# A change to a kernel

A Trainium2 kernel in raw Bass. Each change is traced through the code before it is run; then its result is given, and at the end why.

## The inputs

From the reference program:

~~~python
kernel_name = 'mk_decoder_preln_d4_seqx_r8_3357f6'
~~~

The reference program's inputs, by name, type and shape:

~~~text
x: float32 [8, 128, 128]
ctx_1024: float32 [8, 128, 128]
mask_BxSxS2_bf0: bool [8, 128, 128]
L0_attn_Wq: float32 [128, 1024]
L0_attn_Wkv: float32 [128, 64]
L0_attn_null_kv: float32 [64]
L0_attn_Wout: float32 [1024, 128]
L0_xattn_Wk: float32 [128, 128]
L0_xattn_bk: float32 [128]
L0_xattn_Wq: float32 [128, 128]
L0_xattn_bq: float32 [128]
L0_xattn_Wv: float32 [128, 128]
L0_xattn_bv: float32 [128]
L0_xattn_W1: float32 [128, 512]
L0_xattn_b1: float32 [512]
L0_xattn_W2: float32 [512, 128]
L0_xattn_b2: float32 [128]
L0_ffn_w_gate: float32 [512, 128]
L0_ffn_w_up: float32 [512, 128]
L0_ffn_w_down: float32 [128, 512]
L1_attn_in_proj_w: float32 [644, 128]
L1_attn_conv_w: float32 [384, 4]
L1_attn_conv_b: float32 [384]
L1_attn_init_states: float32 [4, 64, 64]
L1_attn_dt_bias: float32 [4]
L1_attn_A_log: float32 [4]
L1_attn_D: float32 [4]
L1_attn_norm_w: float32 [256]
L1_attn_out_proj_w: float32 [128, 256]
L1_xattn_wq_w: float32 [128, 128]
L1_xattn_wq_b: float32 [128]
L1_xattn_wk_w: float32 [128, 128]
L1_xattn_wk_b: float32 [128]
L1_xattn_wv_w: float32 [128, 128]
L1_xattn_wv_b: float32 [128]
L1_xattn_wo_w: float32 [128, 128]
L1_xattn_wo_b: float32 [128]
L1_ffn_router_scale: float32 [128]
L1_ffn_router_w: float32 [128, 8]
L1_ffn_gating_w: float32 [8, 2, 256, 128]
L1_ffn_linear_w: float32 [8, 256, 128]
L1_ffn_per_expert_scale: float32 [8]
L2_attn_Wq: float32 [128, 768]
L2_attn_Wk: float32 [128, 768]
L2_attn_Wv: float32 [128, 1536]
L2_attn_Wg: float32 [128, 1536]
L2_attn_Wo: float32 [1536, 128]
L2_attn_conv_q: float32 [768, 4]
L2_attn_conv_k: float32 [768, 4]
L2_attn_conv_v: float32 [1536, 4]
L2_attn_Wgk: float32 [128, 12]
L2_attn_Wb: float32 [128, 12]
L2_attn_b_b: float32 [12]
L2_attn_A_log: float32 [12]
L2_attn_dt_bias: float32 [12]
L2_attn_g_norm_weight: float32 [128]
L2_xattn_w_q: float32 [128, 128]
L2_xattn_b_q: float32 [128]
L2_xattn_w_k: float32 [128, 128]
L2_xattn_b_k: float32 [128]
L2_xattn_w_v: float32 [128, 128]
L2_xattn_b_v: float32 [128]
L2_xattn_w_o: float32 [128, 128]
L2_xattn_b_o: float32 [128]
L2_ffn_router_w: float32 [64, 128]
L2_ffn_correction_bias: float32 [64]
L2_ffn_up_w: float32 [64, 128, 64]
L2_ffn_down_w: float32 [64, 64, 128]
L2_ffn_shared_up_w: float32 [128, 256]
L2_ffn_shared_down_w: float32 [256, 128]
L3_attn_w_r: float32 [128, 128]
L3_attn_w_k: float32 [128, 128]
L3_attn_w_v: float32 [128, 128]
L3_attn_w_g: float32 [128, 128]
L3_attn_w_o: float32 [128, 128]
L3_attn_time_maa_k: float32 [128]
L3_attn_time_maa_v: float32 [128]
L3_attn_time_maa_r: float32 [128]
L3_attn_time_maa_g: float32 [128]
L3_attn_time_decay: float32 [16]
L3_attn_time_faaaa: float32 [16]
L3_attn_ln_g: float32 [128]
L3_attn_ln_b: float32 [128]
L3_xattn_Wq: float32 [128, 128]
L3_xattn_Wk: float32 [128, 128]
L3_xattn_Wv: float32 [128, 128]
L3_xattn_Wo: float32 [128, 128]
L3_ffn_W1: float32 [8, 128, 512]
L3_ffn_b1: float32 [8, 512]
L3_ffn_W2: float32 [8, 512, 128]
L3_ffn_b2: float32 [8, 128]
L3_ffn_Wr: float32 [128, 8]
L3_ffn_br: float32 [8]
~~~

## The kernel

This version passes the check below. Parts that the changes do not touch are left out, as marked.

~~~python
import numpy as np
import concourse.bass as bass
from concourse import mybir
F32 = mybir.dt.float32
BF16 = mybir.dt.bfloat16
U8 = mybir.dt.uint8
ALU = mybir.AluOpType
ACT = mybir.ActivationFunctionType
X = mybir.AxisListType.X
B, T, D = 8, 128, 128
H, HD = 16, 8
TOK = B * T
# ... lines 13 to 51 left out
        at, rows, cols = self.places[name]
# ... lines 53 to 55 left out
def bc(ap, axis, n):
    a = ap.unsqueeze(axis)
    shape = list(a.shape)
    shape[axis] = n
    return a.to_broadcast(shape)
# ... lines 61 to 172 left out
def multi_query_attention(nc, g, w, st):
    NH, DH, Q = 16, 64, 4
# ... lines 175 to 889 left out
    ternary, rows = TernaryWeights(nc, g, st), QuantisedRows(nc, g, st)
# ... lines 891 to 1141 left out
class GroupedRouter:
    E, G, SCALE = 64, 8, 2.5
    def __init__(self, nc, g, w, st):
# ... lines 1145 to 1147 left out
        self.score, self.biased, self.chosen, self.rest = (st.sb(s, [T, B, E]) for s in ("score", "biased", "chosen", "rest"))
# ... lines 1149 to 1169 left out
    def score_groups(self, dve, half):
        nc, G = self.nc, self.G
        score, biased, chosen, rest = (self.of(t, half) for t in (self.score, self.biased, self.chosen, self.rest))
        top1, top2, count = (self.by_group(t, half) for t in (self.top1, self.top2, self.count))
        g_biased, g_chosen, g_rest = (self.groups(t, half) for t in (self.biased, self.chosen, self.rest))
# ... lines 1175 to 1205 left out
    def choose_experts(self, dve, half):
        nc = self.nc
        biased, rest, best = (self.of(t, half) for t in (self.biased, self.rest, self.best))
# ... lines 1209 to 1211 left out
        for b in range(4):
            nc.vector.match_replace(rest[:, b, :], best[:, b, :], biased[:, b, :], NEG)
        dve.drain()
    def weigh_experts(self, dve, half):
        nc = self.nc
        score, chosen, rest, combine = (self.of(t, half) for t in (self.score, self.chosen, self.rest, self.combine))
        total = self.total[:, 4 * half:4 * half + 4]
        nc.vector.tensor_scalar(chosen, rest, NEG, None, ALU.is_equal)
# ... lines 1220 to 1502 left out
    rows, shift = g.bias_rows, st.sb("shift", [128, E * TILES])
# ... lines 1504 to 1598 left out
    rows = QuantisedRows(nc, g, st)
# ... lines 1600 to 2128 left out
def state_space(nc, g, w, st):
    norm, ahead = Norm(nc, g, st), Norm(nc, g, st, ahead=True)
    NH, DH, DS, TAPS = 4, 64, 64, 4
# ... lines 2132 to 2134 left out
    rows = (128, 128, DS, DS)
# ... lines 2136 to 2146 left out
    names = ("gain_turned", "gain_kept", "proj", "tapped", "convolved", "silu_done", "z_made", "z_kept", "dt_made", "dt_read",
             "abs_ready", "e_ready", "u_ready", "log_ready", "rate_ready", "a_ready", "skip_ready", "staged", "products",
             "decay_ready", "pairs", "summed", "gated", "squared", "rms_ready", "y_turned", "yT_kept", "made", "added")
    (gain_turned, gain_kept, proj, tapped, convolved, silu_done, z_made, z_kept, dt_made, dt_read,
     abs_ready, e_ready, u_ready, log_ready, rate_ready, a_ready, skip_ready, staged, products,
# ... lines 2152 to 2163 left out
    with nc.Block() as block:
# ... lines 2165 to 2168 left out
        def _(pool):
            def stage_decays(n):
                after(pool, products, n - 1)
# ... lines 2172 to 2197 left out
        def _(pe):
# ... lines 2199 to 2213 left out
            def mix(n):
# ... lines 2215 to 2230 left out
                last.then_inc(products, 1)
# ... lines 2232 to 2294 left out
        def _(act):
# ... lines 2296 to 2308 left out
            def exp_decays(n):
                u = n % 2
                act.wait_ge(products, n + 1)
# ... lines 2312 to 2352 left out
        def _(dve):
# ... lines 2354 to 2365 left out
            def weigh_pairs(n):
                u = n % 2
                dve.wait_ge(products, n + 1)
# ... lines 2369 to 2378 left out
                u = n % 2
                if n == 0:
                    dve.wait_ge(z_kept, 4)
                dve.wait_ge(summed, n + 1)
                nc.vector.tensor_tensor(heads(base[:, u, :]), heads(ysum[u][:, 0:DI]), bc(decay0[:, n, :], 2, DH), ALU.mult)
                dve.drain()
                nc.vector.tensor_tensor(base[:, u, :], base[:, u, :], ysum[u][:, DI:2 * DI], ALU.add)
                dve.drain()
                after(dve, y_turned, n - 1)
                after(dve, squared, n - 1)
                nc.vector.tensor_tensor(y[:, u, :], base[:, u, :], z[:, n, :], ALU.mult).then_inc(gated, 1)
            def add(n):
                dve.wait_ge(made, n + 1)
                dve.wait_ge(rms_ready, n + 1)
                nc.vector.scalar_tensor_tensor(g.x[:, n, :], out[:, 0:D], rstd[:, n:n + 1], g.x[:, n, :], ALU.mult,
                                               ALU.add).then_inc(added, 1)
            norm.take_moments(dve, 0)
            norm.take_moments(dve, 1)
            norm.scale(dve, 0)
            norm.scale(dve, 1)
            dve.wait_ge(w.loaded, 16)
            dve.wait_ge(gain_kept, 1)
            for j in range(2):
                nc.vector.tensor_scalar(w["w_out"][:, j * D:(j + 1) * D], w["w_out"][:, j * D:(j + 1) * D], gain[:, j:j + 1],
                                        None, ALU.mult)
            dve.wait_ge(dt_made, 1)
            nc.vector.tensor_tensor(dt[:], rows_of(bank[7][:, 0:B * NH], B), bc(w["dt_bias"], 1, B), ALU.add).then_inc(dt_read, 1)
            dve.drain()
            nc.vector.scalar_tensor_tensor(e[:], dt[:], -1.0, dt[:], ALU.mult, ALU.max).then_inc(abs_ready, 1)
            dve.drain()
            nc.vector.tensor_scalar(dt[:], dt[:], 0.0, None, ALU.max)
            dve.wait_ge(e_ready, 1)
            nc.vector.tensor_scalar(u1[:], e[:], 1.0, None, ALU.add).then_inc(u_ready, 1)
            convolve(0)
            dve.wait_ge(log_ready, 1)
            softplus_tail(nc, dve, e[:], u1[:], log_u[:], fix[:])
            dve.drain()
            nc.vector.tensor_tensor(dt[:], dt[:], e[:], ALU.add)
            dve.drain()
            dve.wait_ge(rate_ready, 1)
            nc.vector.scalar_tensor_tensor(a[:], dt[:], -1.0, bc(rate[:], 1, B), ALU.mult, ALU.mult).then_inc(a_ready, 1)
            for m in range(1, 6):
                convolve(m)
            dve.wait_ge(g.tables.loaded, 16)
            for s in range(B + 3):
                if s < B:
                    weigh_pairs(s)
                if s == 0:
                    convolve(6)
                if 3 <= s:
                    add(s - 3)
                if 1 <= s <= B:
                    gate(s - 1)
                if s == 1:
                    convolve(7)
                if s == B - 1:
                    dve.drain()
                    ahead.take_moments(dve, 0)
                if s == B:
                    norm.await_turned(dve, 1)
                    ahead.scale(dve, 0)
    g.norm_scaled, g.norm_kept = 1, 1
def delta_rule(nc, g, w, st):
    norm, ahead = Norm(nc, g, st), Norm(nc, g, st, ahead=True)
    NH, DK, DV, TAPS, G, NB = 12, 64, 128, 4, 4, 32
    GROUPS = NH // G
    ORDER = (2, 3, 0, 1, 4, 5, 6, 7)
    FIRST = (2, 3, 4, 0, 1, 5, 6, 7)
    bank, banks = g.bank, g.banks
    TILES = [M for M in range(8 * GROUPS) if M < 8 or M % 8 < 4]
    pool_tiles = [M for M in TILES if (M == 2 or M >= 8)]
    dve_tiles = [M for M in TILES if M not in pool_tiles]
    rate, beta, e, u1, log_u, fix = (st.sb(x, [T, B, NH]) for x in ("rate", "beta", "e", "u1", "log_u", "fix"))
    a_rate = st.sb("a_rate", [T, NH])
    c = g.region_a[:, 0:8 * TOK].rearrange("p (m b t) -> p m b t", m=8, b=B)
    spare, at = g.region_b[:, w.tile.shape[1]:], 0
    def from_spare(cols):
        nonlocal at
        at += cols
        return spare[:, at - cols:at]
# ... lines 2459 to 2465 stand in the diff
    rk, coef, unscale, qeps = (st.sb(x, [T, B, G]) for x in ("rk", "coef", "unscale", "qeps"))
    norms, norms_T = st.sb("norms", [T, 4, B, 2]), st.sb("norms_T", [128, 2 * T])
    pick = st.sb("pick", [128, 4, NB])
    AT, PT, R = (st.sb(x, [T, B, G, T]) for x in ("AT", "PT", "R"))
    solve = g.banks[:, 6:8, :].rearrange("p a (t s) -> p (a t) s", s=NB)
    blocks = st.sb("blocks", [128, NB, NB])
    later, dec, mcoef = (st.sb(x, [T, 2, G, T]) for x in ("later", "dec", "mcoef"))
    own_taps = st.sb("own_taps", [128, 3, B, T])
    ssum, rstd = st.sb("ssum", [T, 2, G]), st.sb("rstd", [T, 2, G])
    joined = blocks[:].rearrange("p t s -> p (t s)").rearrange("p (b h s) -> p b h s", b=B, h=G)
    z, yT = later[:, 0, :, :], later[:, 1, :, :]
    osq, y = dec[:, 0, :, :], dec[:, 1, :, :]
    carried = mcoef[:, 0, :, :].rearrange("p h (u s) -> p u h s", u=2)
    names = ("wo_scaled", "made", "beta_in", "beta_kept", "abs_ready", "e_ready", "u_ready", "log_ready", "rates_ready",
# ... lines 2480 to 2486 stand in the diff
    (wo_scaled, made, beta_in, beta_kept, abs_ready, e_ready, u_ready, log_ready, rates_ready,
# ... lines 2488 to 2494 stand in the diff
    def place_of(M):
        return FIRST[M] if M < 8 else ORDER[M % 8]
    def weights_of(M):
        hg, m = M // 8, place_of(M)
        name, j = ("q", 2 * hg + m) if m < 2 else ("k", 2 * hg + m - 2) if m < 4 else ("v", G * hg + m - 4)
        return w["w" + name][:, j * 128:(j + 1) * 128], w["conv_" + name][:, j * TAPS:(j + 1) * TAPS]
    def tile_of(M):
        return c[:, place_of(M), :, :]
    def pair_at(M):
        m = M % 8
        return 2 * (m % 3) if M < 8 else 2 * (m % 2)
    def nth(M):
        return TILES.index(M) + 1
    def value_half(hg, H):
        return c[:, 4 + H // 2, 4 * (H % 2):4 * (H % 2) + 4, :]
    def value_weights(hg, H):
        j = G * hg + H // 2
        return w["wv"][:, j * 128:(j + 1) * 128], w["conv_v"][:, j * TAPS:(j + 1) * TAPS]
    def projected(M):
        return banks[:, pair_at(M):pair_at(M) + 2, :].rearrange("p a (b t) -> p (a b) t", t=T)
    def tap_scratch(M, i):
        if pool_tiles.index(M) % 2 == 0:
            return own_taps[:, i, :, :]
        return (later, dec, mcoef)[i][:].rearrange("p u h t -> p (u h) t")
    def first_squares(m):
        return PT[:, 2 * m:2 * m + 2, :, :].rearrange("p b h t -> p (b h t)")
    def flat(bk):
        return rows_of(bk, G)
    def after(engine, sem, value):
        if value > 0:
            engine.wait_ge(sem, value)
    def tile_read(engine, M):
        engine.wait_ge(tapped, nth(M))
        if M in dve_tiles:
            engine.wait_ge(convolved, dve_tiles.index(M) + 1)
    def tile_done(engine, M):
        if M in dve_tiles:
            engine.wait_ge(convolved, dve_tiles.index(M) + 1)
        else:
            engine.wait_ge(pooled, pool_tiles.index(M) + 1)
    bank_y, bank_out, bank_carry, bank_norm, bank_rates = bank[0], bank[2:5], bank[1], bank[7], bank[6]
    bank_gate, bank_half = bank[4:6], bank[5:7]
    banks_keys = (banks[:, 0:2, :], banks[:, 2:4, :])
    bank_seg, bank_values, bank_join = bank[4:6], bank[6:8], bank[4:6]
    def out_of(k):
        return bank_out[k % B % 3]
    BLOCKS = [slice(NB * b, NB * b + NB) for b in range(4)]
    with nc.Block() as block:
        @block.sync
        def _(sp):
            start_loads(sp, st.loads, [])
        @block.gpsimd
        def _(pool):
            def add_taps(M):
                pool.wait_ge(tapped, nth(M))
                for i in range(3):
                    s = TAPS - 1 - i
                    if i > 0:
                        pool.drain()
                    last = nc.gpsimd.tensor_tensor(tile_of(M)[:, :, s:T], tile_of(M)[:, :, s:T],
                                                   tap_scratch(M, i)[:, :, 0:T - s], ALU.add)
                last.then_inc(pooled, 1)
            def square_tile(M, out):
                pool.wait_ge(silu_ready, nth(M))
                if M >= 8:
                    after(pool, normed, 4 * (M // 8) + M % 8)
                    after(pool, blocks_taken, M // 8)
                tile = tile_of(M).rearrange("p b t -> p (b t)")
                nc.gpsimd.tensor_tensor(out, tile, tile, ALU.mult).then_inc(squared, 1)
            def key_norms(hg, part):
                pool.wait_ge(k_norms_in, hg + 1)
                at = slice(2 * part, 2 * part + 2)
                nc.gpsimd.tensor_tensor(rk[:, at, :], rk[:, at, :], power[:, at, :], ALU.pow).then_inc(rk_ready, 1)
            def stage_decays(k):
                n, u = k % B, k % 2
                heads = slice(G * (k // B), G * (k // B) + G)
                after(pool, seg_made, k - 1)
                if n == 0:
                    pool.wait_ge(rates_ready, 1)
                    after(pool, o_made, k)
# ... lines 2575 to 2595 left out
            nc.gpsimd.memset(half_inverse[0:NB, :, :, NB:64], 0.0).then_inc(zeros_set, 1)
# ... lines 2597 to 2627 left out
        def _(pe):
# ... lines 2629 to 2645 left out
            def project_values(hg, H):
# ... lines 2647 to 2649 left out
                elif H == 1:
                    pe.wait_ge(upper_ready, 4 * hg)
# ... lines 2652 to 2669 left out
            def tile_norms(hg, m):
                if m == 0:
                    pe.wait_ge(pick_set, 1)
                    after(pe, upper_ready, 4 * hg)
# ... lines 2674 to 2676 left out
                for j in range(4):
                    squares = sq if hg else first_squares(m)
                    last = nc.tensor.matmul(bank_norm[BLOCKS[j], 0:2 * T], pick[:, ORDER[m], :], squares[:, 256 * j:256 * j + 256],
# ... lines 2680 to 2716 left out
            def turn_values(k):
# ... lines 2718 to 2726 left out
                after(pe, r_ready, k - 1)
                for h in range(G):
                    last = nc.tensor.transpose(bank_values[u][:, h * DV:(h + 1) * DV], c[:, 4 + h, n, :], g.ident)
                last.then_inc(values_made, 1)
            def join(hg, half):
                if half == 0:
                    pe.wait_ge(lower_ready, hg + 1)
                    pe.wait_ge(gate_kept, B * hg + B)
                for i in range(16):
                    n, h = 4 * half + i // G, i % G
                    q = G * n + h
                    for b in (0, 2):
                        last = nc.tensor.matmul(bank_join[half][BLOCKS[b + 1], NB * i:NB * i + NB],
                                                AT[BLOCKS[b], n, h, BLOCKS[b + 1]], lower_c[BLOCKS[b], :, q],
                                                start=True, stop=True)
                last.then_inc(join_made, 1)
            def corners(hg, half):
                if half == 0:
                    pe.wait_ge(upper_ready, 4 * hg + 2)
                pe.wait_ge(join_kept, 2 * hg + half + 1)
                pe.wait_ge(join_kept_too, 2 * hg + half + 1)
                for i in range(16):
                    n, h = 4 * half + i // G, i % G
                    q = G * n + h
                    for b in (0, 2):
                        last = nc.tensor.matmul(bank_join[half][BLOCKS[b], NB * i:NB * i + NB], joined[BLOCKS[b + 1], n, h, :],
                                                AT[BLOCKS[b + 1], n, h, BLOCKS[b + 1]], start=True, stop=True)
                last.then_inc(corner_made, 1)
                for i in range(16):
                    n, h = 4 * half + i // G, i % G
                    last = nc.tensor.matmul(bank_join[half][BLOCKS[1], NB * i:NB * i + NB], AT[BLOCKS[1], n, h, BLOCKS[1]],
                                            joined[BLOCKS[1], n, h, :], start=True, stop=True)
                last.then_inc(low_made, 1)
            def carry_beside_far_corner(k, carries, corners):
# ... lines 2761 to 2769 left out
                if corners:
                    m = n - 1 if carries else B - 1
                    if m == 0:
                        pe.wait_ge(upper_ready, 4 * hg + 4)
# ... lines 2774 to 2843 left out
                        project(first + B + j)
                    make_gate(first + 2 * j)
                    make_gate(first + 2 * j + 1)
                join(hg, 0)
                join(hg, 1)
                corners(hg, 0)
                corners(hg, 1)
                for s in range(B + 3):
                    k = first + s
                    if s <= B:
                        carry_beside_far_corner(k if s < B else k - 1, s < B, s > 0)
                    if s >= 3:
                        turn_outputs(k - 3)
                    if more and s < B:
                        project_values(hg + 1, s)
                    if 1 <= s <= B:
                        solve_values(k - 1)
                    if more and s in (0, 1, 4, 5):
                        tile_norms(hg + 1, (0, 1, None, None, 2, 3)[s])
                    if more and s in (2, 6):
                        turn_norms(hg + 1, s // 4)
                    if s >= 3:
                        project_out(k - 3)
                    if 1 <= s <= B:
                        outputs(k - 1)
                    if more and s == B + 1:
                        keys(first + B)
                        decays(first + B)
                        turn_values(first + B)
                    if not more and s == B:
                        ahead.turn(pe, 0, bank[5])
        @block.scalar
        def _(act):
            def scale_taps(M):
                hg, m = M // 8, M % 8
                act.wait_ge(proj, nth(M))
                if hg > 0:
                    act.wait_ge(keys_made, B * hg)
                taps = weights_of(M)[1]
                if M in pool_tiles:
                    j = pool_tiles.index(M)
                    after(act, pooled, j - 1)
                    if j % 2 == 1:
                        after(act, p_ready, B * hg)
                    for i in range(3):
                        nc.scalar.activation(tap_scratch(M, i), projected(M), ACT.Copy, scale=taps[:, i:i + 1])
                nc.scalar.activation(tile_of(M), projected(M), ACT.Copy, scale=taps[:, 3:4]).then_inc(tapped, 1)
            def scale_values_tap(hg, H):
                act.wait_ge(v_proj, 8 * (hg - 1) + H + 1)
                if H == 0:
                    act.wait_ge(values_made, B * hg)
                nc.scalar.activation(value_half(hg, H), rows_of(bank_half[H % 2], 4), ACT.Copy,
                                     scale=value_weights(hg, H)[1][:, 3:4]).then_inc(v_tapped, 1)
            def silu_values(hg, H):
                act.wait_ge(v_convolved, 8 * (hg - 1) + H + 1)
                tile = value_half(hg, H)
                nc.scalar.activation(tile, tile, ACT.Silu).then_inc(v_ready, 1)
            def silu(M):
                tile_done(act, M)
                tile = tile_of(M)
                nc.scalar.activation(tile, tile, ACT.Silu).then_inc(silu_ready, 1)
            def keep_norms_T(hg, r):
                act.wait_ge(normed, 4 * hg + 2 * r + 2)
                after(act, norms_turned, 2 * hg + r)
                nc.scalar.activation(norms_T[:], bank_norm[:, 0:2 * T], ACT.Copy).then_inc(norms_T_kept, 1)
            def keep_gate(k):
                n = k % B
                act.wait_ge(gate_made, k + 1)
                after(act, gated, B * (k // B))
                nc.scalar.activation(gate[:, n, :], bank_gate[n % 2], ACT.Silu).then_inc(gate_kept, 1)
            def exp_decays(k):
                n, u = k % B, k % 2
                act.wait_ge(seg_made, k + 1)
                nc.scalar.activation(bank_seg[u], bank_seg[u], ACT.Exp).then_inc(dec_ready, 1)
            def keep_blocks(k):
                n = k % B
                act.wait_ge(a_ready, k + 1)
                if n == 0 and k > 0:
                    act.wait_ge(normed, 4 * (k // B) + 4)
                for b in (0, 1):
# ... lines 2924 to 2929 stand in the diff
                if n == 0:
                    act.wait_ge(coef_ready, k // B + 1)
                    after(act, y_made, k)
                for h in range(G):
                    last = nc.scalar.activation(R[:, n, h, :], bank_values[u][:, h * DV:(h + 1) * DV], ACT.Copy,
                                                scale=unscale[:, n, h:h + 1])
# ... lines 2936 to 2941 stand in the diff
                act.wait_ge(lower_ready, hg + 1)
                after(act, carry_made, B * hg)
                nc.scalar.activation(half_inverse[BLOCKS[b], :, :, BLOCKS[b]].rearrange("p b h s -> p (b h) s"),
                                     lower_c[BLOCKS[b], :, :].rearrange("p s q -> p q s"), ACT.Copy).then_inc(lower_kept, 1)
            def keep_corners(hg, half):
                act.wait_ge(corner_made, 2 * hg + half + 1)
                for b in (0, 2):
                    last = nc.scalar.activation(AT[BLOCKS[b], 4 * half:4 * half + 4, :, BLOCKS[b + 1]].rearrange("p b h t -> p (b h) t"),
                                                rows_of(bank_join[half][BLOCKS[b], :], 16), ACT.Copy)
                last.then_inc(corner_kept, 1)
            def keep_carry(k):
                act.wait_ge(carry_made, k + 1)
                if k % B == 0 and k // B + 1 < GROUPS:
                    act.wait_ge(pooled, pool_tiles.index(k + B + 3) + 1)
                after(act, far_made, k - 1)
                nc.scalar.activation(carried[64:128, k % 2, :, :], rows_of(bank_carry[64:128, 0:256], G), ACT.Copy).then_inc(carry_kept, 1)
            def keep_far(k):
                act.wait_ge(far_made, k + 1)
                nc.scalar.activation(AT[0:64, k % B, :, 64:128], rows_of(bank_carry[0:64, 0:256], G), ACT.Copy).then_inc(far_kept, 1)
            def keep_z(k):
                act.wait_ge(y_made, k + 1)
                after(act, o_made, k)
                nc.scalar.activation(z, flat(bank_y), ACT.Copy).then_inc(z_kept, 1)
            def square(k):
                act.wait_ge(o_made, k + 1)
                after(act, var_ready, k)
                nc.scalar.activation(osq, flat(out_of(k)), ACT.Square).then_inc(squares_ready, 1)
            def keep_yT(k):
                act.wait_ge(o_turned, k + 1)
                after(act, out_made, k)
                nc.scalar.activation(yT, flat(out_of(k)), ACT.Copy).then_inc(yT_kept, 1)
            act.wait_ge(w.loaded, 16)
            nc.scalar.activation(a_rate[:], w["a_log"], ACT.Exp)
            norm.keep(act, 0, bank[6])
            norm.keep(act, 1, bank[7])
            scale_taps(0)
            scale_taps(1)
            scale_taps(2)
            scale_taps(3)
            act.wait_ge(abs_ready, 1)
            nc.scalar.activation(e[:], e[:], ACT.Exp, scale=-1.0).then_inc(e_ready, 1)
            nc.scalar.activation(beta[:], beta[:], ACT.Exp, scale=-1.0).then_inc(beta_kept, 1)
            scale_taps(4)
            scale_taps(5)
            act.wait_ge(u_ready, 1)
            nc.scalar.activation(log_u[:], u1[:], ACT.Ln).then_inc(log_ready, 1)
            silu(0)
            silu(1)
            silu(2)
            silu(3)
            scale_taps(6)
            keep_norms_T(0, 0)
            silu(4)
            scale_taps(7)
            silu(5)
            silu(6)
            silu(7)
            exp_decays(0)
            scale_values(0)
            keep_norms_T(0, 1)
            for hg in range(GROUPS):
                first, more = B * hg, hg + 1 < GROUPS
                for k in range(first + 1, first + B):
                    exp_decays(k)
# ... lines 3006 to 3011 stand in the diff
                    keep_gate(first + 2 * j)
                    keep_gate(first + 2 * j + 1)
# ... lines 3014 to 3022 stand in the diff
                    k = first + s
                    if 1 <= s <= B:
                        keep_far(k - 1)
                    if s >= 3:
                        keep_yT(k - 3)
                    if s < B:
                        keep_carry(k)
                    if more and s == 0:
                        silu(first + B + 3)
                    if more and s < B:
                        scale_values_tap(hg + 1, s)
                    if 1 <= s <= B:
                        keep_z(k - 1)
                    if more and s in (2, 6):
                        keep_norms_T(hg + 1, s // 4)
                    if more and 2 <= s <= B + 1:
                        silu_values(hg + 1, s - 2)
                    if 1 <= s <= B:
                        square(k - 1)
                    if more and s == B + 1:
                        exp_decays(first + B)
                        scale_values(first + B)
                    if not more and s == B:
                        ahead.keep(act, 0, bank[5])
        @block.vector
        def _(dve):
            def tap(M, i):
                s = TAPS - 1 - i
                tile, taps = tile_of(M)[:, :, s:T], weights_of(M)[1]
                if i == 0:
                    dve.wait_ge(tapped, M + 1)
                else:
                    dve.drain()
                last = nc.vector.scalar_tensor_tensor(tile, projected(M)[:, :, 0:T - s], taps[:, i:i + 1], tile,
                                                      ALU.mult, ALU.add)
                if i == TAPS - 2:
                    last.then_inc(convolved, 1)
            def tap_values(hg, H, i):
                s = TAPS - 1 - i
                tile, taps = value_half(hg, H)[:, :, s:T], value_weights(hg, H)[1]
                if i == 0:
                    dve.wait_ge(v_tapped, 8 * (hg - 1) + H + 1)
                else:
                    dve.drain()
                last = nc.vector.scalar_tensor_tensor(tile, rows_of(bank_half[H % 2], 4)[:, :, 0:T - s], taps[:, i:i + 1], tile,
                                                      ALU.mult, ALU.add)
                if i == TAPS - 2:
                    last.then_inc(v_convolved, 1)
            def keep_norms(hg, r):
                dve.wait_ge(norms_turned, 2 * hg + r + 1)
                tiles = slice(2 - 2 * r, 4 - 2 * r)
                for s in range(2):
                    at = (2 + s) * T
                    last = nc.vector.tensor_copy(norms[:, tiles, s::2, :].rearrange("p i j e -> p j i e"),
                                                 bank_norm[:, at:at + T].rearrange("p (j i e) -> p j i e", j=4, e=2)[:, :, tiles, :])
                last.then_inc(norms_kept, 1)
            def key_norms(hg):
                dve.drain()
                after(dve, a_ready, B * hg)
                after(dve, r_ready, B * hg)
                for j in range(2):
                    last = nc.vector.tensor_scalar(rk[:, :, 2 * j:2 * j + 2], norms[:, 2 + j, :, :], 1e-6, None, ALU.add)
                    nc.vector.tensor_scalar(unscale[:, :, 2 * j:2 * j + 2], norms[:, 2 + j, :, :], 1e-6, -1.0, ALU.add, ALU.mult)
                last.then_inc(k_norms_in, 1)
            def coefficients(hg):
                heads = slice(hg * G, hg * G + G)
                dve.drain()
                dve.wait_ge(rk_ready, 4 * hg + 4)
                after(dve, mcoef_ready, B * hg)
                nc.vector.tensor_tensor(coef[:], rk[:], beta[:, :, heads], ALU.mult)
                nc.vector.tensor_tensor(unscale[:], unscale[:], rk[:], ALU.mult)
                dve.drain()
                nc.vector.scalar_tensor_tensor(coef[:], coef[:], -1.0, rk[:], ALU.mult, ALU.mult).then_inc(coef_ready, 1)
            def query_norms():
                dve.drain()
                for j in range(2):
                    nc.vector.tensor_scalar(qeps[:, :, 2 * j:2 * j + 2], norms[:, j, :, :], 1e-6, 1e-5 * DK, ALU.add, ALU.mult)
            def scale_decays(k):
                u = k % 2
                dve.wait_ge(dec_ready, k + 1)
                dve.wait_ge(mcoef_ready, k + 1)
                if k % B == 0:
                    after(dve, var_ready, k)
                if k % B == 1:
                    after(dve, o_turned, k - 1)
                nc.vector.tensor_tensor(dec[:, u, :, :], flat(bank_seg[u]), mcoef[:, u, :, :], ALU.mult).then_inc(scaled, 1)
            def by_parity(t):
                return t.rearrange("p (j e) t -> p e j t", e=2)
            def decayed(k, half):
                return banks_keys[k % 2].rearrange("p e (j x t) -> p e j x t", j=2, x=2)[:, :, :, half, :]
            def decayed_keys(k):
                n, u = k % B, k % 2
                dve.drain()
                dve.wait_ge(keys_made, k + 1)
                if n == 0:
                    after(dve, y_made, k)
                    after(dve, o_made, k)
                nc.vector.tensor_tensor(by_parity(AT[:, n, :, :]), decayed(k, 1), by_parity(dec[:, u, :, :]),
                                        ALU.mult).then_inc(a_ready, 1)
                if k in (0, 4):
                    dve.wait_ge(normed, 2 + k // 2)
                nc.vector.tensor_tensor(by_parity(PT[:, n, :, :]), decayed(k, 0), by_parity(dec[:, u, :, :]),
                                        ALU.mult)
                if n == 0 and k > 0:
                    dve.wait_ge(normed, 4 * (k // B) + 4)
                for b in (2, 3):
                    for_pairs = blocks_in[BLOCKS[b], :, G * n:G * n + G].rearrange("p t (j e) -> p e j t", e=2)
                    last = nc.vector.tensor_tensor(for_pairs, decayed(k, 1)[BLOCKS[b], :, :, BLOCKS[b]],
                                                   by_parity(dec[BLOCKS[b], u, :, BLOCKS[b]]), ALU.mult)
                last.then_inc(p_ready, 1)
            def invert_blocks(hg):
                dve.drain()
                dve.wait_ge(blocks_act, B * (hg + 1))
# ... lines 3136 to 3157 stand in the diff
                                      bank_join[half][BLOCKS[1], :]).then_inc(join_kept, 1)
            def keep_low(hg, half):
                dve.wait_ge(low_made, 2 * hg + half + 1)
                after(dve, carry_made, B * hg)
                nc.vector.tensor_copy(half_inverse[BLOCKS[1], 4 * half:4 * half + 4, :, 0:NB].rearrange("p b h s -> p (b h) s"),
                                      rows_of(bank_join[half][BLOCKS[1], :], 16)).then_inc(low_kept, 1)
            def square_sums(k):
                n, u = k % B, k % 2
                dve.wait_ge(squares_ready, k + 1)
                after(dve, rstd_ready, k - 1)
                nc.vector.tensor_reduce(ssum[:, u, :], osq, X, ALU.add)
                dve.drain()
                nc.vector.scalar_tensor_tensor(ssum[:, u, :], ssum[:, u, :], 1.0 / DV, qeps[:, n, :], ALU.mult,
                                               ALU.add).then_inc(var_ready, 1)
            def gate_outputs(k):
                n, u = k % B, k % 2
                dve.wait_ge(rstd_ready, k + 1)
                after(dve, o_turned, k)
                for h in range(G):
                    last = nc.vector.scalar_tensor_tensor(y[:, h, :], out_of(k)[:, h * DV:(h + 1) * DV], rstd[:, u, h:h + 1],
                                                          gate[:, n, h * DV:(h + 1) * DV], ALU.mult, ALU.mult)
                last.then_inc(gated, 1)
            def add_outputs(k):
                n = k % B
                dve.wait_ge(out_made, k + 1)
                nc.vector.tensor_tensor(g.x[:, n, :], g.x[:, n, :], out_of(k)[:, 0:D], ALU.add).then_inc(added, 1)
            def read_rates():
                dve.wait_ge(made, 2)
                nc.vector.tensor_tensor(rate[:], rows_of(bank_rates[:, 0:B * NH], B), bc(w["dt_bias"], 1, B), ALU.add)
                nc.vector.tensor_tensor(beta[:], rows_of(bank_rates[:, B * NH:2 * B * NH], B), bc(w["b_b"], 1, B),
                                        ALU.add).then_inc(beta_in, 1)
                dve.drain()
                nc.vector.scalar_tensor_tensor(e[:], rate[:], -1.0, rate[:], ALU.mult, ALU.max).then_inc(abs_ready, 1)
                dve.drain()
                nc.vector.tensor_scalar(rate[:], rate[:], 0.0, None, ALU.max)
            def finish_rates():
                dve.wait_ge(log_ready, 1)
                softplus_tail(nc, dve, e[:], u1[:], log_u[:], fix[:])
                dve.drain()
                nc.vector.tensor_tensor(rate[:], rate[:], e[:], ALU.add)
                dve.drain()
                nc.vector.scalar_tensor_tensor(rate[:], rate[:], -1.0, bc(a_rate[:], 1, B), ALU.mult, ALU.mult).then_inc(rates_ready, 1)
            norm.take_moments(dve, 0)
            norm.take_moments(dve, 1)
            norm.scale(dve, 0)
            norm.scale(dve, 1)
            dve.wait_ge(w.loaded, 16)
            nc.vector.tensor_scalar(w["wo"], w["wo"], w["o_norm"], None, ALU.mult).then_inc(wo_scaled, 1)
            for i in range(3):
                tap(0, i)
            for i in range(3):
                tap(1, i)
            read_rates()
            for i in range(3):
                tap(3, i)
            dve.wait_ge(e_ready, 1)
            nc.vector.tensor_scalar(u1[:], e[:], 1.0, None, ALU.add).then_inc(u_ready, 1)
            dve.wait_ge(beta_kept, 1)
            nc.vector.tensor_scalar(beta[:], beta[:], 1.0, None, ALU.add)
            dve.drain()
            nc.vector.reciprocal(beta[:], beta[:])
            for i in range(3):
                tap(4, i)
            finish_rates()
            keep_norms(0, 0)
            key_norms(0)
            for i in range(3):
                tap(5, i)
            for i in range(3):
                tap(6, i)
            coefficients(0)
            for i in range(3):
                tap(7, i)
            for hg in range(GROUPS):
                first, more = B * hg, hg + 1 < GROUPS
                if hg == 0:
                    scale_decays(0)
                    decayed_keys(0)
                    keep_norms(0, 1)
                    query_norms()
                for k in range(first + 1, first + B):
                    scale_decays(k)
# ... lines 3240 to 3287 left out
def build(nc, dram, out, layouts, first=0, last=12):
    g = Net()
    g.dram = dram
    g.banks = nc.alloc_psum_tensor("banks", [128, 8, HALF], F32)
# ... lines 3292 to 3396 left out
def every_row(v, rows=128):
# ... lines 3398 to 3490 left out
~~~

## The check

Each version is built for the chip and then run in the instruction-level simulator with its race detector on. The run must end, and the outputs must be finite and agree with the reference within bounds. A version can fail by a data race, a semaphore race, a deadlock, NaN or inf, wrong values, a read of memory that it has not written, or a refusal by the build. The simulator fills memory that was never written with NaN and refuses most reads of bytes that still belong to an earlier tile. The race detector takes semaphore waits and drains, with what follows from them, as order. Queue order serves between TensorE's matmuls and transposes, except in the row-tile case below; on another engine it does not order a compute instruction's write after an earlier compute instruction's read, whatever the distance. It also counts as data races, when nothing orders them, two engines on one PSUM bank and 32-partition quadrant, reads included; two matmuls from different row tiles of one tiling mode into one bank and quadrant; and two Pool instructions in which different Q7 cores both read or both write the same 16 partitions, the cores being counted from each operand's start partition. A wait on an engine's compute instruction covers its earlier compute instructions. Most reads of SBUF or PSUM bytes last written under another tensor's name are refused, padding included.

## Change 1, to the kernel above

~~~diff
--- before.py
+++ after.py
@@ -2459,7 +2459,7 @@
     gate = from_spare(B * G * DV).rearrange("p (b d) -> p b d", b=B)
     sq = from_spare(TOK)
     blocks_in = sq.rearrange("p (t q) -> p t q", t=NB)
-    step_out = from_spare(256)
+    products = from_spare(2 * 256)
     lower_c = g.h[:].rearrange("p b d -> p (b d)").rearrange("p (s q) -> p s q", s=NB)
     half_inverse = g.region_c[:, 0:2048].rearrange("p (b h s) -> p b h s", b=B, h=G)
     power = st.sb("power", [T, B, G])
@@ -2480,7 +2480,7 @@
              "power_set", "pick_set", "zeros_set", "proj", "tapped", "convolved", "pooled", "v_proj", "v_tapped", "v_convolved", "v_ready", "silu_ready", "squared",
              "normed", "norms_T_kept", "norms_turned", "norms_kept", "k_norms_in", "rk_ready", "coef_ready", "gate_made",
              "gate_kept", "later_ready", "mcoef_ready", "seg_made", "dec_ready", "scaled", "keys_made", "a_ready", "p_ready",
-             "blocks_act", "blocks_taken", "values_made", "r_ready", "lower_ready", "upper_ready",
+             "blocks_act", "blocks_taken", "rest_copied", "row_done", "product_made", "rest_done", "values_made", "r_ready", "lower_ready", "upper_ready",
              "join_made", "join_kept", "join_kept_too", "lower_kept", "corner_made", "corner_kept", "low_made", "low_kept",
              "carry_made", "carry_kept", "far_made", "far_kept", "y_made", "z_kept", "o_made", "squares_ready",
              "var_ready", "rstd_ready", "gated", "o_turned", "yT_kept", "out_made", "added")
@@ -2488,7 +2488,7 @@
      power_set, pick_set, zeros_set, proj, tapped, convolved, pooled, v_proj, v_tapped, v_convolved, v_ready, silu_ready, squared,
      normed, norms_T_kept, norms_turned, norms_kept, k_norms_in, rk_ready, coef_ready, gate_made,
      gate_kept, later_ready, mcoef_ready, seg_made, dec_ready, scaled, keys_made, a_ready, p_ready,
-     blocks_act, blocks_taken, values_made, r_ready, lower_ready, upper_ready,
+     blocks_act, blocks_taken, rest_copied, row_done, product_made, rest_done, values_made, r_ready, lower_ready, upper_ready,
      join_made, join_kept, join_kept_too, lower_kept, corner_made, corner_kept, low_made, low_kept,
      carry_made, carry_kept, far_made, far_kept, y_made, z_kept, o_made, squares_ready,
      var_ready, rstd_ready, gated, o_turned, yT_kept, out_made, added) = (st.sem(x) for x in names)
@@ -2924,6 +2924,10 @@
                     last = nc.scalar.activation(blocks_in[BLOCKS[b], :, G * n:G * n + G].rearrange("p t h -> p h t"),
                                                 AT[BLOCKS[b], n, :, BLOCKS[b]], ACT.Copy)
                 last.then_inc(blocks_act, 1)
+            def copy_rest(hg):
+                act.wait_ge(blocks_taken, hg + 1)
+                act.wait_ge(r_ready, B * (hg + 1))
+                nc.scalar.activation(solve[:, NB // 2:NB, :], blocks[:, NB // 2:NB, :], ACT.Copy).then_inc(rest_copied, 1)
             def scale_values(k):
                 n, u = k % B, k % 2
                 act.wait_ge(values_made, k + 1)
@@ -2936,6 +2940,7 @@
                 last.then_inc(r_ready, 1)
             def keep_join(hg, half):
                 act.wait_ge(join_made, 2 * hg + half + 1)
+                act.wait_ge(upper_ready, 4 * hg + 2)
                 nc.scalar.activation(joined[BLOCKS[3], 4 * half:4 * half + 4, :, :].rearrange("p b h s -> p (b h s)"),
                                      bank_join[half][BLOCKS[3], :], ACT.Copy).then_inc(join_kept_too, 1)
             def keep_lower(hg, b):
@@ -3006,6 +3011,7 @@
                     keep_blocks(k - 1)
                     scale_values(k)
                 keep_blocks(first + B - 1)
+                copy_rest(hg)
                 for j in range(4):
                     if more:
                         scale_taps(first + B + j)
@@ -3014,9 +3020,9 @@
                     if more and j >= 1:
                         silu(first + B + j - 1)
                 keep_lower(hg, 0)
+                keep_lower(hg, 1)
                 keep_join(hg, 0)
                 keep_join(hg, 1)
-                keep_lower(hg, 1)
                 keep_corners(hg, 0)
                 keep_corners(hg, 1)
                 for s in range(B + 3):
@@ -3136,22 +3142,35 @@
                 dve.wait_ge(r_ready, B * (hg + 1))
                 nc.vector.transpose(blocks[:], blocks_in).then_inc(blocks_taken, 1)
                 dve.drain()
-                nc.vector.tensor_copy(solve, blocks[:])
+                nc.vector.tensor_copy(solve[:, 0:NB // 2, :], blocks[:, 0:NB // 2, :])
+                rows, rests = (NB - 2) * hg, (NB - 3) * hg
+                for j in range(1, NB - 1):
+                    rest = NB - 2 - j
+                    product = products[:, 256 * (j % 2):256 * (j % 2) + rest * j].rearrange("p (i c) -> p i c", c=j)
+                    if j >= 2:
+                        dve.wait_ge(row_done, rows + j - 1)
+                    if rest > 0:
+                        nc.vector.tensor_tensor(product, bc(blocks[:, j + 2:NB, j], 2, j), bc(blocks[:, j, 0:j], 1, rest),
+                                                ALU.mult).then_inc(product_made, 1)
+                    if j == 1:
+                        dve.drain()
+                        dve.wait_ge(rest_copied, hg + 1)
+                    else:
+                        dve.wait_ge(rest_done, rests + j - 1)
+                    nc.vector.scalar_tensor_tensor(blocks[:, j + 1, 0:j], blocks[:, j, 0:j], blocks[:, j + 1, j:j + 1],
+                                                   solve[:, j + 1, 0:j], ALU.mult, ALU.add).then_inc(row_done, 1)
+                    if rest > 0:
+                        dve.wait_ge(product_made, rests + j)
+                        nc.vector.tensor_tensor(solve[:, j + 2:NB, 0:j], solve[:, j + 2:NB, 0:j], product,
+                                                ALU.add).then_inc(rest_done, 1)
+                    if j == 2:
+                        nc.vector.memset(blocks[:].rearrange("p t s -> p (t s)")[:, 0:NB * NB:NB + 1], 1.0)
                 dve.drain()
-                nc.vector.memset(solve.rearrange("p t s -> p (t s)")[:, 0:NB * NB:NB + 1], 1.0)
-                dve.drain()
-                for j in range(1, NB - 1):
-                    rest = NB - 1 - j
-                    product = step_out[:, 0:rest * j].rearrange("p (i c) -> p i c", i=rest)
-                    nc.vector.tensor_tensor(product, bc(blocks[:, j + 1:NB, j], 2, j), bc(solve[:, j, 0:j], 1, rest), ALU.mult)
-                    dve.drain()
-                    nc.vector.tensor_tensor(solve[:, j + 1:NB, 0:j], solve[:, j + 1:NB, 0:j], product, ALU.add)
-                    dve.drain()
                 after(dve, lower_kept, 2 * hg)
-                nc.vector.transpose(lower_c, solve.rearrange("p t s -> p s t")).then_inc(lower_ready, 1)
+                nc.vector.transpose(lower_c, blocks[:].rearrange("p t s -> p s t")).then_inc(lower_ready, 1)
             def place_upper(b):
                 nc.vector.transpose(AT[BLOCKS[b], :, :, BLOCKS[b]].rearrange("p b h t -> p t (b h)"),
-                                    solve[BLOCKS[b], :, :]).then_inc(upper_ready, 1)
+                                    blocks[BLOCKS[b], :, :]).then_inc(upper_ready, 1)
             def keep_join(hg, half):
                 dve.wait_ge(join_made, 2 * hg + half + 1)
                 nc.vector.tensor_copy(joined[BLOCKS[1], 4 * half:4 * half + 4, :, :].rearrange("p b h s -> p (b h s)"),
~~~

### Trace

1. Hunks in order.
- Spare: `step_out` (256 columns) becomes `products` (512 columns), taken from `spare`.
- Names, twice: `rest_copied, row_done, product_made, rest_done` are added after `blocks_taken` in both lists, at the same position.
- ACT: new `copy_rest(hg)` copies `blocks[:, 16:32, :]` to `solve[:, 16:32, :]`.
- ACT `keep_join` gains `act.wait_ge(upper_ready, 4 * hg + 2)`.
- ACT order: `copy_rest(hg)` follows the last `keep_blocks`; `keep_lower(hg, 1)` moves before both joins.
- DVE `invert_blocks`: finished rows are now built in `blocks`, partial sums stay in `solve` (banks 6 and 7), products alternate between two slots, and most drains become semaphore waits. `lower_c` and `place_upper` now read `blocks`.

2. Space and shapes. The new slice grows the spare use by 256 columns; the width of `spare` is left out, so no total can be formed. The product width is (30-j)*j: 29 at j=1, 225 at j=15, 29 at j=29, all at most 256. At j=30, `rest` is 0 and the slice is `0:0`, rearranged with c=30; the instructions using it are guarded by `rest > 0`. Whether an empty view is accepted is not shown.

3. Arithmetic. Is each entry still the same inverse? At j=1, `blocks[2,0] = blocks[1,0]*blocks[2,1] + solve[2,0]`, and solve rows 3..31 receive `blocks[i,1]*blocks[1,0]`. At j=2, `blocks[3,0:2] = blocks[2,0:2]*blocks[3,2] + solve[3,0:2]`, where the sum already holds j=1's term. At j=30, row 31 takes its last term. Coefficient `blocks[i,j]` with i>=j+2 is read before row i is rewritten at step i-1, and column i-1 of row i is never overwritten. The values agree with the old recurrence.

4. Diagonal. The memset at j=2 writes flat indices 0, 33, ..., 1023. DVE's first-half copy reads the diagonal too, but j=1's `dve.drain()` follows it. ACT's copy reads rows 16..31, and `dve.wait_ge(rest_copied, hg + 1)` precedes the memset. Products read columns below the diagonal, and the row writes stop at column j-1. The bytes are disjoint, and the drain after the loop covers the final reads.

5. Counts. `row_done` rises 30 times per group, matching `rows=(NB-2)*hg`. `product_made` and `rest_done` rise for j=1..29, matching `(NB-3)*hg`. With hg=1, j=2 waits for row_done 31, rest_done 30 and product_made 31, each already issued by then. At j=30 the waits are row_done rows+29 and rest_done rests+29; both exist. No new wait points at a future increment.

6. Slots and rows. Does product j overwrite a slot still being read? At j=3 slot 1 was read by j=1's addition; j=2 waited for `rest_done` rests+1. At j=16, j=15 waited for rests+14. Does the row write at j overwrite a coefficient that product j-1 is reading? `dve.wait_ge(product_made, rests + j)` at the end of step j-1 closes it. Solve's additions are chained by `rest_done`. The Vector page of the Trainium skill says its DRAIN does not by itself make a same-engine read-after-write safe; these explicit waits supply what is needed.

7. PSUM. `solve[:, 0:16, :]` is 512 fp32, exactly bank 6; the ACT half is bank 7. The two copies therefore do not meet in one bank. DVE touches bank 7 first at j=1's addition, after `rest_copied`. ACT's earlier read of bank 7 by `scale_values` is ordered by its own wait on r_ready 8*(hg+1), and DVE's earlier reads by `blocks_taken`. The first printed PE reuse waits for `upper_ready`. The row instruction has SBUF inputs and a single PSUM tensor input, which the PSUM page permits.

8. ACT waiting. Can `copy_rest` deadlock? DVE's transpose needs blocks_act 8*(hg+1) and r_ready 8*(hg+1), both produced before `copy_rest` on ACT. The moved `keep_lower` waits for `lower_ready` and an old `carry_made`, so it can proceed.

9. The alias. `joined = blocks[:]...` is the same storage as `blocks`. Previously `place_upper` read `solve`; now `place_upper(b)` reads `blocks[BLOCKS[b], :, :]`. PE `corners` waits for upper_ready 4*hg+2 and uses AT's blocks 1 and 3, so the first two calls are evidently b=1 and b=3. ACT writes `joined[BLOCKS[3], ...]`, and its new wait for 4*hg+2 closes that pair.

10. What orders DVE's own write to `joined[BLOCKS[1], ...]` after `place_upper(1)`'s read? DVE `keep_join` has only `dve.wait_ge(join_made, 2 * hg + half + 1)`. PE's `join(hg, 0)` waits for `lower_ready` hg+1 and `gate_kept` 8*hg+8. `lower_ready` is raised by the transpose into `lower_c`, before any `place_upper`. `gate_kept` comes from ACT's `keep_gate`, which precedes ACT's `keep_join`; the printed waits on that path name `gate_made` and `gated`, never the new `upper_ready`. For hg=0, join_made 1 can thus arrive with upper_ready still 0. Queue order on DVE does not order a write after an earlier read in this check. For half=1, join_made 2 is reached the same way.

11. Could a drain in the DVE main sequence separate them? Those calls are left out. Before the change `place_upper` read PSUM and `keep_join` wrote SBUF, so no printed dependency called for one. If the unseen sequence placed the join first, the block-1 data would instead be overwritten before the read.

12. Other alias users. `place_upper(0)` and `(2)` read partitions that neither join copy writes. The next group's transpose into `blocks` follows `invert_blocks`' opening drain. ACT's earlier read of `blocks` was already awaited through `rest_copied`.

13. Weighing. The recurrence, slot reuse, counts and bank split close. The fault met first is the missing order between DVE's `place_upper(1)` read and its `keep_join` write over the same bytes; ACT received that wait and DVE did not. The forecast is a data race, with doubt because the DVE call sequence is unseen.

Verdict before the run: it fails with a data race (chance of passing: 35 in 100).

### Result

The version failed with a data race.

~~~text
RaceCondition: Single-core race (core 0)
WRITE(L2_attn_blocks) without proper synchronization with prior op READ(L2_attn_blocks) which is DVE instruction #957, but this WRITE is only synchronized with DVE instructions through #956.
Prior Instruction I-9259 : DVE StreamTranspose out=[dt.float32@L2_attn_AT_set+131104:[[4096, 32], [1, 32], [128, 32]]] in=[dt.float32@L2_attn_blocks_set+32768:[[1024, 32], [1, 1024]]]  update:S[L2_attn_upper_ready]++1
Current Instruction I-9262 : DVE TensorCopy wait:S[L2_attn_join_made]>=1 out=[dt.float32@L2_attn_blocks_set+32768:[[1024, 32], [1, 512]]] in=[dt.float32@banks_set+133120:[[4096, 32], [1, 512]]]  update:S[L2_attn_join_kept]++1
~~~

## Trying a fix

Step 10 found it: prior DVE #957 (I-9259) is `place_upper(1)` reading `blocks` partitions 32 to 63, and I-9262 is `keep_join(0, 0)` overwriting them after only `join_made` >= 1. A drain there covers the read whatever the order of the left-out `place_upper` calls.

~~~diff
--- before.py
+++ after.py
@@ -3173,4 +3173,5 @@
                                     blocks[BLOCKS[b], :, :]).then_inc(upper_ready, 1)
             def keep_join(hg, half):
+                dve.drain()
                 dve.wait_ge(join_made, 2 * hg + half + 1)
                 nc.vector.tensor_copy(joined[BLOCKS[1], 4 * half:4 * half + 4, :, :].rearrange("p b h s -> p (b h s)"),
~~~

The drain completes `place_upper(1)` before either half of `joined[BLOCKS[1]]` is written, in both groups. It waits for no count, so it adds no deadlock, and no space is taken. ACT's write to block 3 already waits for `upper_ready`. What remains is a second fault behind the first, in the later corner steps or in group 1's reuse of banks 6 and 7, where several callers are left out. Chance of passing: 83 in 100.

The patched version passed the check.

The run confirms that a drain in DVE `keep_join` closes the race; the patched version was not run on a chip. It cures the fault but adds more order than needed: it awaits all earlier Vector work, and again at half 1. The cause's "whatever the order" holds only for calls issued before the join. The forecast's "in both groups" is false: `GROUPS = NH // G` is 12 // 4, so three.

## Why change 1 failed

The deciding rule comes from the check's text: queue order on DVE does not order a write after an earlier read. The passing kernel had the same `keep_join` wait, but there `place_upper` read `solve` in PSUM, so no Vector read of `blocks` was left open when the join copy wrote its alias `joined`.

On a chip harm is unlikely, not run. The PSUM page calls the queue strict FIFO, and the Vector page's model holds an instruction whose SBUF output starts in another quadrant than the last. If `place_upper(3)` lies between, as the count 4*hg+2 suggests, both it and `keep_join` are held until earlier Vector work has finished. That is a model and the call order is left out.

The trace in hindsight. Step 10 decided it, and holds. Recounted: product width (30-j)*j peaks at 225; `row_done` rises 30 times per group and `product_made` 29; at hg=1, j=2 the waits are 31, 30 and 31; the memset ends at 1023. Step 9's "evidently b=1 and b=3" was inferred from the count and from what `corners` reads; the runs do not contradict it. Step 11 rested on left-out calls; the message settles that no drain separated the pair and that the read came first. Step 2's doubts about the empty view and the space are settled by the patched version, as is the product chain for this check. No second fault showed.

To carry over. When a change moves a read to a buffer that has an alias, list every later writer of each alias, same engine included, and find a wait or drain that covers the moved read. A wait added for one engine's writer orders the other's only if that writer in turn waits, directly or through others, for something ordered after it.
